# Patch embedding, two-stage attention pooling, two delta-rule layers with gated feed-forward

A Trainium2 kernel in raw Bass, and a series of changes to it. Each change is traced through the code, then its result is given.

The sync queue loads inputs and layer weights by DMA, GpSimd fills constants and sums patches, PE runs all matmuls and its transposes into one PSUM tensor `ps` of eight banks, and ScalarE and the DVE read those banks back into SBUF. After the patch embedding and the pooling attention, `layer(l)` runs twice on ScalarE, the DVE and PE: a norm, the k, q, beta and v projections, masked block products `apm`, a five-level blockwise inversion followed by the solves, an output projection, and a gated feed-forward. The feed-forward weights in `wf` are rounded to a small per-block grid on the DVE by `quantize`, which waits on its own semaphore `s_dq` between dependent instructions. Explicit semaphores order everything across engines; many count a fixed number of increments per layer, so waits take the form `EACH[name] * l + k`.

## The inputs

The reference program's inputs, by name, type and shape:

~~~text
x: float32 [64, 3, 84, 84]
L0_tok_pixel_masks: float32 [4, 1, 168, 168]
L0_tok_conv_w: float32 [256, 3, 14, 14]
L0_tok_class_emb: float32 [256]
L0_tok_la_ln_q_g: float32 [256]
L0_tok_la_ln_q_b: float32 [256]
L0_tok_la_wq: float32 [256, 256]
L0_tok_la_ln_kv_g: float32 [256]
L0_tok_la_ln_kv_b: float32 [256]
L0_tok_la_wkv: float32 [256, 512]
L0_tok_la_proj_w: float32 [256, 256]
L0_tok_la_proj_b: float32 [256]
L0_tok_ga_ln_q_g: float32 [256]
L0_tok_ga_ln_q_b: float32 [256]
L0_tok_ga_wq: float32 [256, 256]
L0_tok_ga_ln_kv_g: float32 [256]
L0_tok_ga_ln_kv_b: float32 [256]
L0_tok_ga_wkv: float32 [256, 512]
L0_tok_ga_proj_w: float32 [256, 256]
L0_tok_ga_proj_b: float32 [256]
L0_tok_mod_w: float32 [256, 256]
L0_tok_mod_b: float32 [256]
L0_attn_Wq: float32 [2, 256, 256]
L0_attn_Wk: float32 [2, 256, 256]
L0_attn_Wv: float32 [2, 256, 256]
L0_attn_Wb: float32 [2, 256, 8]
L0_attn_Wo: float32 [2, 256, 256]
L0_attn_onorm_w: float32 [2, 32]
L0_attn_norm1_w: float32 [2, 256]
L0_attn_norm2_w: float32 [2, 256]
L0_attn_Wg: float32 [2, 256, 1408]
L0_attn_Wd: float32 [2, 704, 256]
L0_attn_final_norm_w: float32 [256]
L0_ffn_w_gate: float32 [704, 256]
L0_ffn_w_up: float32 [704, 256]
L0_ffn_w_down: float32 [256, 704]
~~~

## The kernel

This version passes the check below. Parts that the changes do not touch are left out, as marked.

~~~python
from contextlib import ExitStack
import concourse.bass as bass
from concourse import mybir
ALU = mybir.AluOpType
ACT = mybir.ActivationFunctionType
AX = mybir.AxisListType
F32 = mybir.dt.float32
I32 = mybir.dt.int32
P = 128
C = 256
CH = C // P
H = 8
DH = C // H
HP = P // DH
IMGS = 64
SLOTS = 5
NT = IMGS * SLOTS
NW = 4 * IMGS
NP_ = 9
KC, KP = 5, 118
GRP = 3 * P
LAYERS = 2
INTER = 704
FC = 6
HALVES = 2
NG = 20
PJ = 5
NB = NG // 2
EPS_LN, EPS_RMS = 1e-5, 1e-6
SCALE = C ** -0.5
(V_CLS, V_LQG, V_LQB, V_LKG, V_LKB, V_LPB, V_GQG, V_GQB, V_GKG, V_GKB, V_GPB, V_MB, V_N1, V_N2, V_FW,
 V_ON) = (0, 2, 4, 6, 8, 10, 12, 14, 16, 18, 20, 22, 24, 28, 32, 34)
NVEC = 36
T_KV, T_Q, T_PR, T_GQ, T_GKV, T_GP, T_MOD = 0, 1024, 1536, 2048, 2560, 3584, 4096
NTW = 4608
L_Q, L_K, L_VB, L_B, L_O, L_G, L_D = 0, 512, 1024, 1552, 1568, 2080, 4896
NLW = 6432
K_ID, K_BLK, K_AP, K_IC, K_LV = 0, 128, 256, 384, 416
NK = 576
LEVELS = 5
NBW = INTER // 16
ROUND_HALF = 1.5 * 2 ** 22
TIE_DOWN = 1.0 - 2.0 ** -22
def build(nc, xp, cw_d, vec_d, wt_d, wl_d, wf_d, cst_d, out):
    ctx = ExitStack()
    with ctx:
        def sb(name, shape, dt=F32):
            return ctx.enter_context(nc.sbuf_tensor(name, shape, dt))
        class Names:
            pass
        vec = sb("vec", [P, NVEC])
        cst = sb("cst", [P, NK])
        cwb = sb("cwb", [P, 2 * KC * C])
        cmean = sb("cmean", [KP, KC])
        wt = sb("wt", [P, NTW])
        wkvg = sb("wkvg", [P, CH, 2 * C])
        wl = sb("wl", [P, NLW])
# ... lines 58 to 119 left out
        tc_ = vf[:, 1344:1984].rearrange("p (g n) -> p g n", g=NG)
        yc = vf[:, 1984:2624].rearrange("p (g n) -> p g n", g=NG)
        uc = vf[:, 2624:3264].rearrange("p (g n) -> p g n", g=NG)
        osb = vf[:, 3264:3904].rearrange("p (g n) -> p g n", g=NG)
        osq = vf[:, 3904:4544].rearrange("p (g n) -> p g n", g=NG)
        oss = sb("oss", [P, NG])
        h1 = sb("h1", [P, 3, C])
        xn = pf[:, 0:3 * C].rearrange("p (t n) -> p t n", t=3)
        stt = sb("stt", [P, 3, 6])
        mv = sb("mv", [P, 3, 2])
        rs3 = sb("rs3", [P, 3])
        xqT = pf[:, 3 * C:3 * C + CH * NT].rearrange("p (c n) -> p c n", c=CH)
        hh = big[:, 0:3 * INTER].rearrange("p (t n) -> p t n", t=3)
        sgu = big[:, 3 * INTER:4 * INTER]
        hqT = big[:, 3072:3072 + FC * NT].rearrange("p (i n) -> p i n", i=FC)
        qa = sb("qa", [P, 2, 48 * 16])
        qs = sb("qs", [P, 4, 48])
        ps = ctx.enter_context(nc.psum_tensor("ps", [P, 8, 512], F32))
        def bank32(b, r):
            return ps[r, b, 0:NT].rearrange("p (g n) -> p g n", n=32)
        def both(x, q):
            return x[32 * q:32 * q + 32, :, :].rearrange("p (a g) n -> p a (g n)", a=2)
        ident = cst[:, K_ID:K_ID + P]
        blk = cst[:, K_BLK:K_BLK + P]
        map_ = cst[:, K_AP:K_AP + P]
        ic = cst[:, K_IC:K_IC + 32]
        wkv = wt[:, T_KV:T_KV + 1024].rearrange("p (c n) -> p c n", c=CH)
        gwkv = wt[:, T_GKV:T_GKV + 1024].rearrange("p (c n) -> p c n", c=CH)
        def tw(at):
            return wt[:, at:at + 512].rearrange("p (c n) -> p c n", c=CH)
        def lw(at, n=C, c=CH):
            return wl[:, at:at + c * n].rearrange("p (c n) -> p c n", c=c)
# ... lines 152 to 161 left out
        EACH = {
# ... lines 163 to 168 left out
        S = {n: ctx.enter_context(nc.semaphore("s_" + n)) for n in (*once.split(), *EACH)}
        s_x = [ctx.enter_context(nc.semaphore(f"s_patches{g}")) for g in range(6)]
        s_dq = ctx.enter_context(nc.semaphore("s_quant_step"))
        blk_ = ctx.enter_context(nc.Block())
        def load_layer(sp, l, what):
            if what == 0:
                sp.dma_start(wl[:, 0:L_G], wl_d[l, :, 0:L_G]).then_inc(S["lwa"], 16)
            else:
                sp.dma_start(wl[:, L_G:NLW], wl_d[l, :, L_G:NLW]).then_inc(S["lwb"], 16)
        @blk_.sync
        def _(sp):
            sp.dma_start(cw[:, :, :], cw_d).then_inc(S["cw"], 16)
            sp.dma_start(xg[:, 0], xp[0]).then_inc(s_x[0], 16)
            sp.dma_start(vec[:, :], vec_d).then_inc(S["vecs"], 16)
            sp.dma_start(cst[:, :], cst_d).then_inc(S["consts"], 16)
            sp.dma_start(xg[:, 1], xp[1]).then_inc(s_x[1], 16)
            sp.dma_start(wt[:, :], wt_d).then_inc(S["tokw"], 16)
# ... lines 186 to 204 left out
        def _(pool):
            nc.gpsimd.memset(ones[:, :], 1.0 / C).then_inc(S["ones"], 1)
            nc.gpsimd.memset(h1[:, 2, :], 0.0).then_inc(S["zeros"], 1)
            n = 0
            for g in range(6):
                pool.wait_ge(s_x[g], 16)
                hf = g // 3
                for a in range(3):
# ... lines 213 to 216 left out
                    if n and not (g % 3 == 0 and a == 1):
                        pool.wait_ge(S["xsum"], n)
                    nc.gpsimd.tensor_tensor(xs[:, hf], old, new, ALU.add).then_inc(S["xsum"], 1)
                    n += 1
            pool.wait_ge(S["attn"], 1)
# ... lines 222 to 227 left out
            for l in range(LAYERS):
# ... lines 229 to 231 left out
                nc.gpsimd.tensor_copy(wbx[:, :, :, :].rearrange("p c h d -> p (c h) d"),
                                      wb.rearrange("p c h -> p (c h)").unsqueeze(2).broadcast_to([P, CH * H, DH])
                                      ).then_inc(S["wbx"], 1)
        def rsqrt(act_, out_, in_, sem, eps, scale=1.0, k=None, layer=None):
            nc.scalar.activation(out_, in_, ACT.Ln, bias=eps, scale=scale).then_inc(S[sem], 1)
            act_.wait_ge(S[sem], k if layer is None else EACH[sem] * layer + k)
            nc.scalar.activation(out_, out_, ACT.Exp, scale=-0.5).then_inc(S[sem], 1)
        @blk_.scalar
        def _(act_):
            nc.scalar.preload_act_table_set("natural_log_exp_and_others")
            def square_group(g):
                if g == 3:
                    act_.wait_ge(S["stat_mm"], 1)
                for c in range(CH):
                    act_.wait_ge(S["copied"], 2 * g + c + 1)
                    nc.scalar.activation(sq[:, c, g % 3 * GRP:(g % 3 + 1) * GRP], pecT[:, c, g * GRP:(g + 1) * GRP],
                                         ACT.Square).then_inc(S["squared"], 1)
# ... lines 249 to 258 left out
            def red_sq(hf):
                if hf:
                    act_.wait_ge(S["var_mm"], hf)
                act_.wait_ge(S["centered"], hf + 1)
                nc.scalar.activation(redq[:, :, :], redc[:, :, :], ACT.Square).then_inc(S["csq"], 1)
            def red_rs(hf):
                act_.wait_ge(S["var_mm"], hf + 1)
                if hf:
                    act_.wait_ge(S["lnq"], 4 * hf)
                rsqrt(act_, rsr[:, :], ps[:, 5, 128:256], "rstd", EPS_LN, k=2 * hf + 1)
            def q_copy(hf):
                act_.wait_ge(S["q_mm"], hf + 1)
                nc.scalar.copy(q_sb[:, hf, :], ps[:, 5, 256:512]).then_inc(S["q"], 1)
            def rk_half(hf):
                act_.wait_ge(S["stat_mm"], hf + 1)
                rsqrt(act_, rk[:, hf, :], ps[:, 7 - hf, 0:NP_], "rk", EPS_LN, k=2 * hf + 1)
            def keep_v(un):
                hf, uu = divmod(un, 5)
                n = min(2, NP_ - 2 * uu)
                act_.wait_ge(S["kv_mm"], un + 1)
                nc.scalar.copy(v_sb[:, hf, 2 * uu:2 * uu + n, :],
                               ps[:, 2 + un % 2, 0:n * C].rearrange("p (n c) -> p n c", n=n)
                               ).then_inc(S["v_kept"], 1)
# ... lines 282 to 326 left out
            def norm(l, half):
                act_.wait_ge(S["x"], EACH["x"] * l + 2 + 2 * half)
                nc.scalar.activation(sqx[:, :, :], xT[:, :, :], ACT.Square).then_inc(S["n_sq"], 1)
                act_.wait_ge(S["n_ms"], EACH["n_ms"] * l + half + 1)
                rsqrt(act_, rs[:, :], ps[:, 0, 0:NT], "n_rs", EPS_RMS, k=2 * half + 1, layer=l)
            def layer(l):
                norm(l, 0)
                nc.scalar.preload_act_table_set("silu_and_others")
                act_.wait_ge(S["k_mm"], EACH["k_mm"] * l + 1)
                nc.scalar.activation(skq[:, 0], ps[:, 1:3, 0:NT], ACT.Silu).then_inc(S["silu"], 1)
                act_.wait_ge(S["q2_mm"], EACH["q2_mm"] * l + 1)
                nc.scalar.activation(skq[:, 1], ps[:, 3:5, 0:NT], ACT.Silu).then_inc(S["silu"], 1)
                for a in range(2):
                    act_.wait_ge(S["silu"], EACH["silu"] * l + a + 1)
                    nc.scalar.activation(kqsq[:, a], skq[:, a], ACT.Square).then_inc(S["silu"], 1)
                act_.wait_ge(S["bt_mm"], EACH["bt_mm"] * l + 1)
                nc.scalar.activation(bt[:, :, :], ps[:, 5:7, 0:NT], ACT.Tanh, scale=0.5).then_inc(S["silu"], 1)
                act_.wait_ge(S["v_mm"], EACH["v_mm"] * l + 1)
                for pj0, n, src in ((0, 2, ps[:, 7, 0:264]), (2, 2, ps[:, 0, 0:264]), (4, 1, ps[:, 7, 264:396])):
                    s = src.rearrange("p (j n) -> p j n", j=n)
                    dst = vs[:, 4 * pj0:4 * pj0 + 4 * n, :].rearrange("p (j h) d -> p j (h d)", j=n)
                    last = nc.scalar.activation(dst, s[:, :, 0:P], ACT.Silu)
                    if pj0 < 4:
                        last.then_inc(S["silu"], 1)
                    last = nc.scalar.activation(tb[:, 4 * pj0:4 * pj0 + 4 * n].rearrange("p (j h) -> p j h", j=n),
                                                s[:, :, P:P + 4], ACT.Tanh, scale=0.5)
                    last.then_inc(S["silu"], 1)
                nc.scalar.preload_act_table_set("natural_log_exp_and_others")
                for a in range(2):
                    act_.wait_ge(S["ss_mm"], EACH["ss_mm"] * l + a + 1)
                    rsqrt(act_, rkq[:, a], ps[:, 1 + 2 * a:3 + 2 * a, 0:NT], "rkq", EPS_RMS, k=2 * a + 1, layer=l)
                for lev in range(1, LEVELS):
                    for b in range(2):
                        act_.wait_ge(S["y_mm"], EACH["y_mm"] * l + 2 * lev + b + 1)
                        if lev > 1:
                            act_.wait_ge(S["z_mm"], EACH["z_mm"] * l + 2 * (lev - 2) + b + 1)
                        nc.scalar.copy(yc[:, NB * b:NB * (b + 1), :], bank32(b, slice(0, P))).then_inc(S["y"], 1)
                act_.wait_ge(S["u1_mm"], EACH["u1_mm"] * l + 1)
                nc.scalar.copy(both(uc, 0), ps[0:32, 4:6, 0:NT]).then_inc(S["u1"], 1)
                act_.wait_ge(S["u2_mm"], EACH["u2_mm"] * l + 1)
                nc.scalar.copy(both(uc, 1), ps[32:64, 4:6, 0:NT]).then_inc(S["u2"], 1)
                act_.wait_ge(S["o_mm"], EACH["o_mm"] * l + 1)
                nc.scalar.activation(osq[:, :, :].rearrange("p (a g) n -> p a (g n)", a=2), ps[:, 6:8, 0:NT],
                                     ACT.Square).then_inc(S["osq"], 1)
                act_.wait_ge(S["oss"], EACH["oss"] * l + 1)
                rsqrt(act_, oss[:, :], oss[:, :], "ors", EPS_RMS, scale=1.0 / DH, k=1, layer=l)
                norm(l, 1)
                nc.scalar.preload_act_table_set("silu_and_others")
                for i in range(FC):
                    act_.wait_ge(S["up_mm"], EACH["up_mm"] * l + i + 1)
                    if i >= 2:
                        act_.wait_ge(S["act"], EACH["act"] * l + i - 1)
                    if i < FC - 1:
                        nc.scalar.activation(sg[:, i % 2, :], ps[:, i % 3, 0:NT], ACT.Silu).then_inc(S["sg"], 1)
                    else:
                        nc.scalar.activation(sg[64:P, i % 2, :], ps[0:64, i % 3, 0:NT], ACT.Silu).then_inc(S["sg"], 1)
# ... lines 383 to 412 left out
                               ps[:, 2 * p, 0:4 * n].rearrange("p (k n) -> p k n", k=4)).then_inc(S["hqT"], 1)
                nc.scalar.copy(hqT[:, 4, P * p:P * p + n], ps[:, 2 * p + 1, 0:n]).then_inc(S["hqT"], 1)
                nc.scalar.copy(hqT[0:64, 5, P * p:P * p + n], ps[0:64, 2 * p + 1, n:2 * n]).then_inc(S["hqT"], 1)
        @blk_.vector
        def _(dve):
            v = nc.vector
            steps = [0]
            def step(ins):
                steps[0] += 1
                ins.then_inc(s_dq, 1)
                dve.wait_ge(s_dq, steps[0])
            def quantize(src, nb, done):
                p = src.shape[0]
                s3 = src.rearrange("p (b n) -> p b n", n=16)
                am, scl, ri = (qs[0:p, k, 0:nb] for k in range(3))
                r, m = (qa[0:p, k, 0:16 * nb] for k in range(2))
                def each(x):
                    return x.unsqueeze(2).broadcast_to([p, nb, 16])
                step(v.tensor_reduce(am, s3, AX.X, ALU.max, apply_absolute_value=True))
                step(v.tensor_scalar(scl, am, 1.0 / 6.0, 1e-12, ALU.mult, ALU.max))
                step(v.reciprocal(ri, scl))
                step(v.tensor_scalar(ri, ri, TIE_DOWN, None, ALU.mult))
                step(v.tensor_tensor(r.rearrange("p (b n) -> p b n", n=16), s3, each(ri), ALU.mult))
                step(v.tensor_scalar(m.bitcast(I32), r.bitcast(I32), 0x7F800000, None, ALU.bitwise_and))
                step(v.tensor_scalar(m, m, 1.0, ROUND_HALF, ALU.max, ALU.mult))
                step(v.tensor_tensor(r, r, m, ALU.add))
                step(v.tensor_tensor(r, r, m, ALU.subtract))
                v.tensor_tensor(s3, r.rearrange("p (b n) -> p b n", n=16), each(scl), ALU.mult).then_inc(S[done], 1)
                dve.wait_ge(S[done], quantized.setdefault(done, 0) + 1)
                quantized[done] += 1
            quantized = {}
            dve.wait_ge(S["cw"], 16)
            v.tensor_reduce(cmean[:, :], cw[:, :, :], AX.X, ALU.add).then_inc(S["cwc"], 1)
            dve.wait_ge(S["cwc"], 1)
            v.tensor_scalar(cmean[:, :], cmean[:, :], 1.0 / C, None, ALU.mult).then_inc(S["cwc"], 1)
            dve.wait_ge(S["cwc"], 2)
            v.tensor_tensor(cwc[:, :, :], cw[:, :, :], cmean[:, :].unsqueeze(2).broadcast_to([KP, KC, C]),
                            ALU.subtract).then_inc(S["cwc"], 1)
            def copy_group(g):
                for c in range(CH):
                    i = 2 * g + c
                    dve.wait_ge(S["conv"], i + 1)
                    v.tensor_copy(pecT[:, c, g * GRP:(g + 1) * GRP], ps[:, i % 4, 0:GRP]).then_inc(S["copied"], 1)
# ... lines 456 to 462 left out
            v.tensor_scalar(clsv[:, 0:2], vec[:, V_CLS:V_CLS + 2], ps[:, 7, 0:1], None,
                            ALU.subtract).then_inc(S["cls_c"], 1)
            copy_group(1)
            dve.wait_ge(S["ffnw"], 16)
# ... lines 467 to 473 left out
            dve.wait_ge(S["cls_n"], 2)
            v.tensor_tensor(clsv[:, 6:8], clsv[:, 6:8], vec[:, V_GQB:V_GQB + 2], ALU.add).then_inc(S["cls_n"], 1)
            quantize(wf[:, INTER:2 * INTER], NBW, "wq")
            dve.wait_ge(S["gq_mm"], 1)
# ... lines 478 to 480 left out
            v.tensor_reduce(u[:, :, :].rearrange("p c h -> p (c h)"),
                            prod[:, :, :].rearrange("p c (h d) -> p (c h) d", h=H), AX.X, ALU.add).then_inc(S["u"], 1)
            copy_group(3)
            def red_a(hf):
                cols = slice(hf * P, (hf + 1) * P)
                dve.wait_ge(S["red_mm"], hf + 1)
                v.tensor_scalar(redT[:, :, cols], ps[:, 4, 0:C].rearrange("p (c n) -> p c n", c=2), 1.0 / NP_, None,
                                ALU.mult).then_inc(S["red"], 1)
            def red_b(hf):
                cols = slice(hf * P, (hf + 1) * P)
                dve.wait_ge(S["mean_mm"], hf + 1)
                dve.wait_ge(S["red"], hf + 1)
                v.tensor_tensor(redc[:, :, :], redT[:, :, cols],
                                ps[:, 5, 0:P].unsqueeze(1).broadcast_to([P, CH, P]), ALU.subtract
                                ).then_inc(S["centered"], 1)
            def red_c(hf):
# ... lines 497 to 504 left out
                for c in range(CH):
                    v.tensor_scalar(lnq[:, c, :], lnq[:, c, :], vec[:, V_LQB + c:V_LQB + c + 1], None,
                                    ALU.add).then_inc(S["lnq"], 1)
            ku = [0]
            def k_signal(ins):
                ku[0] += 1
                ins.then_inc(S["k_used"], 1)
            def scores_bias(hf):
                dve.wait_ge(S["q"], hf + 1)
                dve.wait_ge(S["kvb"], 1)
                if ku[0]:
                    dve.wait_ge(S["k_used"], ku[0])
                else:
                    dve.wait_ge(S["u"], 3)
                k_signal(v.tensor_tensor(prod[:, 0, :], q_sb[:, hf, :], kvb[:, 0:C], ALU.mult))
                dve.wait_ge(S["k_used"], ku[0])
                k_signal(v.tensor_reduce(qkb[:, hf, :], prod[:, 0, :].rearrange("p (h d) -> p h d", h=H), AX.X,
                                         ALU.add))
# ... lines 523 to 534 left out
            def softmax_a(hf):
                def nh(x):
                    return x.unsqueeze(1).broadcast_to([P, NP_, H])
# ... lines 538 to 542 left out
                dve.wait_ge(S["softmax"], 5 * hf + 1)
                v.tensor_tensor(s, s, nh(qkb[:, hf, :]), ALU.add).then_inc(S["k_used"], 1)
                ku[0] += 1
                dve.wait_ge(S["k_used"], ku[0])
                v.tensor_reduce(mx[:, :], s.rearrange("p n h -> p h n"), AX.X, ALU.max).then_inc(S["softmax"], 1)
                dve.wait_ge(S["softmax"], 5 * hf + 2)
                v.tensor_tensor(s, s, nh(mx[:, :]), ALU.subtract).then_inc(S["softmax"], 1)
            def softmax_b(hf):
                def nh(x):
                    return x.unsqueeze(1).broadcast_to([P, NP_, H])
                s = sc[:, hf]
                dve.wait_ge(S["score"], hf + 1)
                v.tensor_reduce(sm[:, :], s.rearrange("p n h -> p h n"), AX.X, ALU.add).then_inc(S["softmax"], 1)
                dve.wait_ge(S["softmax"], 5 * hf + 4)
                v.reciprocal(sm[:, :], sm[:, :]).then_inc(S["softmax"], 1)
# ... lines 558 to 562 left out
            def gather(hf):
# ... lines 564 to 571 left out
                if hf:
                    dve.wait_ge(S["aggr_t"], 1)
                v.tensor_reduce(agg[:, :], vv.rearrange("p n c -> p c n"), AX.X, ALU.add).then_inc(S["agg"], 1)
                dve.wait_ge(S["agg"], 2 * hf + 1)
                v.tensor_tensor(agg[:, :], agg[:, :], kvb[:, C:2 * C], ALU.add).then_inc(S["agg"], 1)
            def local(hf):
                dve.wait_ge(S["aggr_t"], hf + 1)
# ... lines 579 to 625 left out
            v.tensor_tensor(lga[:, :, :], locT[:, :, :], ps[:, 0, 0:NW].unsqueeze(1).broadcast_to([P, CH, NW]),
                            ALU.subtract).then_inc(S["ga_c"], 1)
            quantize(wf[:, 5 * INTER:6 * INTER], NBW, "wq")
            dve.wait_ge(S["ga_rs"], 2)
# ... lines 630 to 634 left out
            for c in range(CH):
                v.tensor_scalar(lga[:, c, :], lga[:, c, :], vec[:, V_GKB + c:V_GKB + c + 1], None,
                                ALU.add).then_inc(S["ga_n"], 1)
            gs = ps[:, 2, :].rearrange("p (j w t) -> p j w t", j=CH, w=4)
            gvp = ps[:, 3, :].rearrange("p (j w t) -> p j w t", j=CH, w=4)
            dve.wait_ge(S["ga_s"], 1)
            v.tensor_reduce(gmx[:, :, :], gs.rearrange("p j w t -> p j t w"), AX.X, ALU.max).then_inc(S["ga_max"], 1)
            dve.wait_ge(S["ga_max"], 1)
            v.tensor_tensor(ge[:, :, :, :], gs, gmx[:, :, :].unsqueeze(2).broadcast_to([P, CH, 4, IMGS]),
                            ALU.subtract).then_inc(S["ga_max"], 1)
            dve.wait_ge(S["mod_mm"], 1)
            for j in range(CH):
                v.tensor_scalar(hT0[:, j, 0:NW], ps[:, 6, j * NW:(j + 1) * NW], vec[:, V_MB + j:V_MB + j + 1], None,
                                ALU.add).then_inc(S["h0"], 1)
            dve.wait_ge(S["ga_e"], 1)
            v.tensor_reduce(gsum[:, :, :], ge[:, :, :, :].rearrange("p j w t -> p j t w"), AX.X, ALU.add
# ... lines 651 to 663 left out
            for j in range(CH):
                v.tensor_scalar(hT0[:, j, NW:NT], ps[:, 7, j * IMGS:(j + 1) * IMGS], vec[:, V_CLS + j:V_CLS + j + 1],
                                vec[:, V_GPB + j:V_GPB + j + 1], ALU.add, ALU.add).then_inc(S["h0"], 1)
            dve.wait_ge(S["x_mean"], 1)
            dve.wait_ge(S["h0"], 4)
            v.tensor_tensor(xT[:, :, :], hT0[:, :, :], ps[:, 0, 0:NT].unsqueeze(1).broadcast_to([P, CH, NT]),
                            ALU.subtract).then_inc(S["x_c"], 1)
            dve.wait_ge(S["x_rs"], 2)
            dve.wait_ge(S["x_c"], 1)
            for c in range(CH):
                v.tensor_tensor(xT[:, c, :], xT[:, c, :], rs[:, :], ALU.mult).then_inc(S["x"], 1)
            def normed(l, half, at):
                dve.wait_ge(S["n_rs"], EACH["n_rs"] * l + 2 * half + 2)
                dve.wait_ge(S["x"], EACH["x"] * l + 2 + 2 * half)
                for c in range(CH):
                    w = vec[:, at + 2 * l + c:at + 2 * l + c + 1]
                    v.scalar_tensor_tensor(hT[:, c, :], xT[:, c, :], w, rs[:, :], ALU.mult, ALU.mult
                                           ).then_inc(S["h"], 1)
            def layer(l):
                normed(l, 0, V_N1)
                dve.wait_ge(S["silu"], EACH["silu"] * l + 10)
                v.scalar_tensor_tensor(bv[:, :, :], tb.unsqueeze(2).broadcast_to([P, NG, DH]), 1.0, vs[:, :, :],
                                       ALU.add, ALU.mult).then_inc(S["kq"], 1)
                dve.wait_ge(S["rkq"], EACH["rkq"] * l + 2)
                v.tensor_tensor(kh[:, :, :], skq[:, 0], rkq[:, 0], ALU.mult).then_inc(S["kq"], 1)
# ... lines 689 to 694 left out
                for i, (pj, n) in enumerate(((0, 2), (2, 2), (4, 1))):
                    b = 4 * (i % 2)
                    dve.wait_ge(S["ap_mm"], EACH["ap_mm"] * l + i + 1)
                    v.tensor_tensor(apm[:, 4 * pj:4 * (pj + n), :].rearrange("p (j h) n -> p h j n", h=HP),
                                    ps[:, b:b + 4, 0:n * P].rearrange("p h (j n) -> p h j n", j=n),
                                    map_.unsqueeze(1).unsqueeze(1).broadcast_to([P, HP, n, P]), ALU.mult
                                    ).then_inc(S["ap"], 1)
                dve.wait_ge(S["kq"], EACH["kq"] * l + 5)
                for lev in range(LEVELS):
                    m = cst[:, K_LV + 32 * lev:K_LV + 32 * lev + 32].bitcast(I32)
                    for b in range(2):
                        g = slice(NB * b, NB * (b + 1))
                        i = 2 * (2 * lev + b)
                        if lev == 0:
                            dve.wait_ge(S["y_mm"], EACH["y_mm"] * l + b + 1)
                        else:
                            dve.wait_ge(S["z_mm"], EACH["z_mm"] * l + 2 * (lev - 1) + b + 1)
                            dve.wait_ge(S["t"], EACH["t"] * l + i - 2)
                        v.copy_predicated(tc_[:, g, :], m.unsqueeze(1).broadcast_to([P, NB, 32]),
                                          bank32(b if lev == 0 else 2 + b, slice(0, P))).then_inc(S["t"], 1)
                        dve.wait_ge(S["t"], EACH["t"] * l + i + 1)
                        v.transpose(ttc[:, g, :].rearrange("p g n -> p (g n)"),
                                    tc_[:, g, :].rearrange("p g n -> p (g n)")).then_inc(S["t"], 1)
                dve.wait_ge(S["u1_mm"], EACH["u1_mm"] * l + 2)
                v.tensor_copy(both(uc, 2), ps[64:96, 4:6, 0:NT]).then_inc(S["u1_two"], 1)
                for a in range(2):
                    dve.wait_ge(S["r_mm"], EACH["r_mm"] * l + a + 1)
                    q = 2 * a + 1
                    v.tensor_tensor(both(bv, q), both(bv, q), ps[32 * q:32 * q + 32, 6:8, 0:NT], ALU.add
                                    ).then_inc(S["b2"], 1)
                dve.wait_ge(S["u2_mm"], EACH["u2_mm"] * l + 2)
                v.tensor_copy(both(uc, 3), ps[96:128, 4:6, 0:NT]).then_inc(S["u2_two"], 1)
                dve.wait_ge(S["osq"], EACH["osq"] * l + 1)
                v.tensor_reduce(oss[:, :], osq[:, :, :], AX.X, ALU.add).then_inc(S["oss"], 1)
                dve.wait_ge(S["ors"], EACH["ors"] * l + 2)
                v.tensor_tensor(osb[:, :, :].rearrange("p (a g) n -> p a g n", a=2),
                                ps[:, 6:8, 0:NT].rearrange("p a (g n) -> p a g n", n=32),
                                oss[:, :].rearrange("p (a g) -> p a g", a=2).unsqueeze(3).broadcast_to([P, 2, NB, DH]),
                                ALU.mult).then_inc(S["on"], 1)
                dve.wait_ge(S["o_t"], EACH["o_t"] * l + 1)
                onw = vec[:, V_ON + l:V_ON + l + 1]
                for p in range(3):
                    src = (ps[:, 2 * 0 + 1, :].rearrange("p (s j n) -> p s j n", s=2, j=2)[:, p] if p < 2 else
                           ps[:, 2, 0:P].rearrange("p (j n) -> p j n", j=2))
                    v.tensor_scalar(oT[:, :, P * p:min(P * p + P, NT)], src, onw, None, ALU.mult
                                    ).then_inc(S["oT"], 1)
                for j in range(CH):
                    dve.wait_ge(S["wo_mm"], EACH["wo_mm"] * l + j + 1)
                    v.tensor_tensor(xT[:, j, :], xT[:, j, :], ps[:, 3 + j, 0:NT], ALU.add).then_inc(S["x"], 1)
                normed(l, 1, V_N2)
                for i in range(FC):
# ... lines 746 to 749 left out
                for j in range(CH):
                    dve.wait_ge(S["dn_mm"], EACH["dn_mm"] * l + j + 1)
                    v.tensor_tensor(xT[:, j, :], xT[:, j, :], ps[:, 6 + j, 0:NT], ALU.add).then_inc(S["x"], 1)
            for l in range(LAYERS):
                layer(l)
# ... lines 755 to 759 left out
            dve.wait_ge(S["fin_y"], 2)
            v.tensor_tensor(hT0[:, :, :], hT0[:, :, :], xT[:, :, :], ALU.add).then_inc(S["fin_y"], 1)
            dve.wait_ge(S["h1"], 2)
            for p in range(3):
# ... lines 764 to 789 left out
        def _(pe):
            mm = nc.tensor.matmul
            def norm_sum(out_, src, weights):
                for c in range(CH):
                    last = mm(out_, weights, src[:, c], start=(c == 0), stop=(c == CH - 1))
                return last
            def conv(g):
                pe.wait_ge(s_x[g], 16)
                for c in range(CH):
                    i = 2 * g + c
                    if i >= 4:
                        pe.wait_ge(S["copied"], i - 3)
                    for k in range(KC):
                        last = mm(ps[:, i % 4, 0:GRP], cwc[:, k, c * P:(c + 1) * P], xg[:, g, k, :],
                                  start=(k == 0), stop=(k == KC - 1))
                    last.then_inc(S["conv"], 1)
            def red(hf):
                pe.wait_ge(S["xsum"], 8 * hf + 8)
                if hf:
                    pe.wait_ge(S["red"], hf)
                for c in range(CH):
                    for k in range(KC):
                        last = mm(ps[:, 4, c * P:(c + 1) * P], cw[:, k, c * P:(c + 1) * P], xs[:, hf, k, :],
                                  start=(k == 0), stop=(k == KC - 1))
                last.then_inc(S["red_mm"], 1)
            def red_mean(hf):
                pe.wait_ge(S["red"], hf + 1)
                if hf:
                    pe.wait_ge(S["q"], hf)
                norm_sum(ps[:, 5, 0:P], redT[:, :, hf * P:(hf + 1) * P], ones[:, :]).then_inc(S["mean_mm"], 1)
            def red_var(hf):
                pe.wait_ge(S["csq"], hf + 1)
                norm_sum(ps[:, 5, P:2 * P], redq[:, :, :], ones[:, :]).then_inc(S["var_mm"], 1)
            def query(hf):
                pe.wait_ge(S["lnq"], 4 * hf + 4)
                for c in range(CH):
                    last = mm(ps[:, 5, C:2 * C], lnq[:, c, :], tw(T_Q)[:, c, :], start=(c == 0), stop=(c == CH - 1))
                last.then_inc(S["q_mm"], 1)
            def stat(hf):
                pe.wait_ge(S["squared"], 6 * hf + 6)
                for t in range(NP_):
                    for c in range(CH):
                        last = mm(ps[:, 7 - hf, t:t + 1], sq[:, c, t * P:(t + 1) * P], ones[:, 0:1],
                                  start=(c == 0), stop=(c == CH - 1))
                last.then_inc(S["stat_mm"], 1)
# ... lines 835 to 847 left out
            K_AT = [2 + 2 * (un + 1) + (4 if un >= 5 else 0) for un in range(10)]
            pe.wait_ge(S["cwc"], 3)
            conv(0)
            pe.wait_ge(S["ones"], 1)
            pe.wait_ge(S["vecs"], 16)
            norm_sum(ps[:, 7, 0:1], vec[:, V_CLS:V_CLS + 2].unsqueeze(2), ones[:, :]).then_inc(S["cls_mm"], 1)
            conv(1)
            pe.wait_ge(S["cls_v"], 1)
            norm_sum(ps[:, 7, 8:9], clsv[:, 2:4].unsqueeze(2), ones[:, :]).then_inc(S["cls_mm"], 1)
            pe.wait_ge(S["tokw"], 16)
            for c in range(CH):
# ... lines 859 to 891 left out
            def to_channels(hf):
                pe.wait_ge(S["agg"], 2 * hf + 2)
                if hf:
                    pe.wait_ge(S["aggT"], hf)
                else:
                    pe.wait_ge(S["red"], 2)
                for c in range(CH):
                    last = nc.tensor.transpose(ps[:, 4, c * P:(c + 1) * P], agg[:, c * P:(c + 1) * P], ident)
                last.then_inc(S["aggr_t"], 1)
            def project(hf):
                pe.wait_ge(S["aggT"], hf + 1)
                if hf:
                    pe.wait_ge(S["loc"], 2 * hf)
                else:
                    pe.wait_ge(S["q"], 2)
                for j in range(CH):
                    for c in range(CH):
                        last = mm(ps[:, 5, j * P:(j + 1) * P], tw(T_PR)[:, c, j * P:(j + 1) * P], aggT[:, c, :],
                                  start=(c == 0), stop=(c == CH - 1))
                last.then_inc(S["proj_mm"], 1)
# ... lines 912 to 918 left out
            pe.wait_ge(S["k_used"], K_AT[8])
            norm_sum(ps[:, 0, 0:NW], locT[:, :, :], ones[:, :]).then_inc(S["ga_mean"], 1)
            pe.wait_ge(S["k_used"], K_AT[9])
            pe.wait_ge(S["v_kept"], 10)
            pe.wait_ge(S["ga_sq"], 1)
            norm_sum(ps[:, 1, 0:NW], lga2[:, :, :], ones[:, :]).then_inc(S["ga_var"], 1)
            pe.wait_ge(S["rk"], 4)
            for j in range(CH):
# ... lines 927 to 946 left out
            for i in range(9):
# ... lines 948 to 955 left out
                else:
                    for k in range(4):
                        kk, nn = 2 * (i - 6) + k // 2, k % 2
                        at = 4 * INTER + nn * INTER + kk * P
                        w = min(P, INTER - kk * P)
                        last = nc.tensor.transpose(ps[0:w, b, k * P:(k + 1) * P], wf[:, at:at + w], ident)
                last.then_inc(S["wq_t"], 1)
            pe.wait_ge(S["ga_agg"], 3)
            for j in range(CH):
                for c in range(CH):
                    last = mm(ps[:, 7, j * IMGS:(j + 1) * IMGS], tw(T_GP)[:, c, j * P:(j + 1) * P], gag[:, c, :],
                              start=(c == 0), stop=(c == CH - 1))
            last.then_inc(S["ga_proj"], 1)
            pe.wait_ge(S["h0"], 4)
            norm_sum(ps[:, 0, 0:NT], hT0[:, :, :], ones[:, :]).then_inc(S["x_mean"], 1)
            pe.wait_ge(S["x_sq"], 1)
            norm_sum(ps[:, 1, 0:NT], sqx[:, :, :], ones[:, :]).then_inc(S["x_var"], 1)
            pe.wait_ge(S["wqT"], 10)
            pe.wait_ge(S["x_rs"], 1)
            def norm(l, half):
                pe.wait_ge(S["n_sq"], EACH["n_sq"] * l + half + 1)
                norm_sum(ps[:, 0, 0:NT], sqx[:, :, :], ones[:, :]).then_inc(S["n_ms"], 1)
            def keep_clock(bank, n):
                for _ in range(n):
                    mm(ps[:, bank, 0:NT], ones[:, :], cst[:, 0:NT], start=True, stop=True)
            def project_to(bank, w, j):
                for c in range(CH):
                    last = mm(ps[:, bank, 0:NT], w(c, j), hT[:, c, :], start=(c == 0), stop=(c == CH - 1))
                return last
            def layer(l):
                pe.wait_ge(S["lwa"], 16 * l + 16)
                pe.wait_ge(S["consts"], 16)
                if l:
                    pe.wait_ge(S["x"], EACH["x"] * l + 2)
                norm(l, 0)
                pe.wait_ge(S["x"], EACH["x"] * l + 2)
                keep_clock(7, 4)
                pe.wait_ge(S["h"], EACH["h"] * l + 2)
                for at, b, name in ((L_K, 1, "k_mm"), (L_Q, 3, "q2_mm")):
                    for j in range(CH):
                        last = project_to(b + j, lambda c, j: lw(at)[:, c, j * P:(j + 1) * P], j)
                    last.then_inc(S[name], 1)
                pe.wait_ge(S["wbx"], EACH["wbx"] * l + 1)
                for j in range(CH):
                    last = project_to(5 + j, lambda c, j: wbx[:, c, HP * j:HP * (j + 1), :].rearrange(
                        "p h d -> p (h d)"), j)
                last.then_inc(S["bt_mm"], 1)
                pe.wait_ge(S["n_rs"], EACH["n_rs"] * l + 2)
                for bank, at, p in ((7, 0, 0), (0, 0, 1)):
                    for c in range(CH):
                        last = mm(ps[:, bank, at:at + 264], hT[:, c, P * p:P * p + P],
                                  wvb[:, c].rearrange("p j n -> p (j n)"), start=(c == 0), stop=(c == CH - 1))
                for a in range(2):
                    for c in range(CH):
                        last = mm(ps[64 * a:64 * a + 64, 7, 264:396], hT[:, c, NW:NT], wvb[:, c, a, :],
                                  start=(c == 0), stop=(c == CH - 1))
                last.then_inc(S["v_mm"], 1)
                for a in range(2):
                    pe.wait_ge(S["silu"], EACH["silu"] * l + a + 3)
                    for j in range(CH):
                        last = mm(ps[:, 1 + 2 * a + j, 0:NT], blk, kqsq[:, a, j, :], start=True, stop=True)
                    last.then_inc(S["ss_mm"], 1)
                pe.wait_ge(S["silu"], EACH["silu"] * l + 5)
                keep_clock(5, 8)
                pe.wait_ge(S["kq"], EACH["kq"] * l + 4)
                pe.wait_ge(S["silu"], EACH["silu"] * l + 10)
                for pj in range(PJ):
                    if pj == 4:
                        pe.wait_ge(S["ap"], EACH["ap"] * l + 1)
                    for a in range(2):
                        sq_, j = (2 * (pj // 2) + a, pj % 2) if pj < 4 else (4, a)
                        for h in range(HP):
                            r = slice(DH * h, DH * h + DH)
                            at = slice(IMGS * sq_, IMGS * sq_ + IMGS)
                            last = mm(ps[64 * a:64 * a + 64, 4 * (pj // 2 % 2) + h, P * (pj % 2):P * (pj % 2) + P],
                                      kh[r, j, at], kbq[r, :, j, at], start=True, stop=True)
                    if pj != 0 and pj != 2:
                        last.then_inc(S["ap_mm"], 1)
                pe.wait_ge(S["ap"], EACH["ap"] * l + 3)
                pe.wait_ge(S["kq"], EACH["kq"] * l + 5)
                for lev in range(LEVELS):
                    for b in range(2):
                        if lev:
                            pe.wait_ge(S["t"], EACH["t"] * l + 2 * (2 * (lev - 1) + b + 1))
                        for k in range(NB):
                            for q in range(4):
                                r = slice(32 * q, 32 * q + 32)
                                own = slice(32 * (q % 2), 32 * (q % 2) + 32)
                                last = mm(ps[r, b, 32 * k:32 * k + 32], apm[r, NB * b + k, own],
                                          tc_[r, NB * b + k, :] if lev else ic[r, :], start=True, stop=True)
                        last.then_inc(S["y_mm"], 1)
                    for b in range(2):
                        if lev:
                            pe.wait_ge(S["y"], EACH["y"] * l + 2 * (lev - 1) + b + 1)
                            for k in range(NB):
                                for q in range(4):
                                    r = slice(32 * q, 32 * q + 32)
                                    last = mm(ps[r, 2 + b, 32 * k:32 * k + 32], ttc[r, NB * b + k, :],
                                              yc[r, NB * b + k, :], start=True, stop=True)
                            last.then_inc(S["z_mm"], 1)
                def solve(q, rhs):
                    r = slice(32 * q, 32 * q + 32)
                    for g in range(NG):
                        last = mm(ps[r, 4 + g // NB, 32 * (g % NB):32 * (g % NB) + 32], ttc[r, g, :], rhs[r, g, :],
                                  start=True, stop=True)
                    return last
                pe.wait_ge(S["t"], EACH["t"] * l + 4 * LEVELS)
                for a in range(2):
                    solve(2 * a, bv).then_inc(S["u1_mm"], 1)
                for a in range(2):
                    pe.wait_ge(S["u1_two" if a else "u1"], l + 1)
                    for g in range(NG):
                        last = mm(ps[64 * a + 32:64 * a + 64, 6 + g // NB, 32 * (g % NB):32 * (g % NB) + 32],
                                  apm[64 * a:64 * a + 32, g, 32:64], uc[64 * a:64 * a + 32, g, :],
                                  start=True, stop=True)
                    last.then_inc(S["r_mm"], 1)
                for a in range(2):
# ... lines 1073 to 1075 left out
                for a in range(2):
                    pe.wait_ge(S["u2_two" if a else "u2"], l + 1)
                    r = slice(64 * a, 64 * a + 64)
                    for g in range(NG):
# ... lines 1080 to 1117 left out
            pe.wait_ge(S["fin_sq"], 1)
            norm_sum(ps[:, 0, 0:NT], sqx[:, :, :], ones[:, :]).then_inc(S["fin_ms"], 1)
            pe.wait_ge(S["fin_y"], 3)
            for p in range(3):
# ... lines 1122 to 1178 left out
def kernel(**inputs):
# ... lines 1180 to 1182 left out
    def a(name):
        return np.asarray(inputs[name])
    def rows(w, chunks):
        return w.reshape(chunks, P, -1).transpose(1, 0, 2).reshape(P, -1)
# ... lines 1187 to 1193 left out
    def vector(w):
        return w.reshape(CH, P).T
# ... lines 1196 to 1201 left out
    cols += [np.tile(a("L0_attn_onorm_w")[l], HP)[:, None] for l in range(LAYERS)]
# ... lines 1203 to 1219 left out
    for name, arr in arrays.items():
        arrays[name] = np.ascontiguousarray(arr)
        args.append(nc.dram_tensor(name, arr.shape, F32, kind="ExternalInput").ap())
    out = nc.dram_tensor("out", (IMGS, SLOTS, C), F32, kind="ExternalOutput").ap()
# ... lines 1224 to 1227 left out
~~~

## The check

Each version is built for the chip and then run in the instruction-level simulator with its race detector on. The run must end, and the outputs must be finite and agree with the reference within bounds. A version can fail by a data race (a PSUM bank conflict among them), a semaphore race, a deadlock, NaN or inf, wrong values, a read of memory that it has not written, or a refusal by the build. The simulator fills memory that was never written with NaN and refuses most reads of bytes that still belong to an earlier tile.

## Change 1, to the kernel above

~~~diff
--- before.py
+++ after.py
@@ -985,11 +985,7 @@
             def layer(l):
                 pe.wait_ge(S["lwa"], 16 * l + 16)
                 pe.wait_ge(S["consts"], 16)
-                if l:
-                    pe.wait_ge(S["x"], EACH["x"] * l + 2)
                 norm(l, 0)
-                pe.wait_ge(S["x"], EACH["x"] * l + 2)
-                keep_clock(7, 4)
                 pe.wait_ge(S["h"], EACH["h"] * l + 2)
                 for at, b, name in ((L_K, 1, "k_mm"), (L_Q, 3, "q2_mm")):
                     for j in range(CH):
~~~

The change removes from the PE's `layer` both waits on `S["x"]` around `norm(l, 0)` and the four `keep_clock` matmuls into bank 7. Two things are to be checked: whether the wait on `S["n_sq"]` inside `norm` orders its write of bank 0 after every earlier read of that bank, and whether the wait on `S["h"]` orders the later matmuls after the reads of the banks they overwrite.

ScalarE reads bank 0 in `norm`'s Ln, in the activations on `ps[:, 0, 0:264]`, in the `yc` copies and in the Silu on `ps[:, i % 3, 0:NT]`. From the `x_c` subtraction on, the DVE reads it in that subtraction, the `apm` product and the level 0 `copy_predicated`. ScalarE's `norm` waits for `S["x"]` at `EACH["x"] * l + 2` before the Square that raises `S["n_sq"]`. The DVE reaches count 2 with the multiplies by `rs`, and 6 with layer 0's `dn_mm` additions, each after its own bank 0 reads. The Trainium skill's PSUM page calls both queues strict FIFO, so `S["n_sq"]` already carries both removed waits.

`normed` raises `S["h"]` only after `S["n_rs"]`, whose increments follow ScalarE's earlier reads and its Ln of bank 0. The DVE's own reads, such as `ps[:, 6 + j, 0:NT]`, precede `S["h"]` in its queue. The matmuls behind `S["h"]` into banks 1 to 7 and then 0 are thus ordered. The four dropped matmuls raised no semaphore, and `v_mm` rewrites bank 7 with `start=(c == 0)` before it is read.

Verdict: it passes the check.

Result: the version passed the check.

## Change 2, to the kernel above

~~~diff
--- before.py
+++ after.py
@@ -1015,8 +1015,6 @@
                     for j in range(CH):
                         last = mm(ps[:, 1 + 2 * a + j, 0:NT], blk, kqsq[:, a, j, :], start=True, stop=True)
                     last.then_inc(S["ss_mm"], 1)
-                pe.wait_ge(S["silu"], EACH["silu"] * l + 5)
-                keep_clock(5, 8)
                 pe.wait_ge(S["kq"], EACH["kq"] * l + 4)
                 pe.wait_ge(S["silu"], EACH["silu"] * l + 10)
                 for pj in range(PJ):
~~~

The change removes from the PE's `layer` the wait for `S["silu"]` at `l`'s fifth count and the eight `keep_clock` matmuls into bank 5 that followed it. Two things are to be checked: whether the remaining waits on `S["kq"]` and `S["silu"]` order the `ap_mm` matmuls after every read of the banks they overwrite, and whether no later instruction depends on what `keep_clock` left in bank 5.

The `ap_mm` matmuls write banks `4 * (pj // 2 % 2) + h`: 0 to 3 for `pj` 0, 1 and 4, and 4 to 7 for `pj` 2 and 3. ScalarE raises `S["silu"]` twice for `skq`, twice for the squares, once for the Tanh on `ps[:, 5:7, 0:NT]`, then 2 + 2 + 1 times over banks 7 and 0. That is ten a layer. The wait at 10 stays in front of the first matmul and contains the removed wait at 5.

The last ScalarE read of banks 1 to 4 is the Ln of `rkq`, which follows the tenth increment in its program, so a wait at 5 never covered it. The wait on `S["kq"]` is unchanged. For `pj` 4, `S["ap"]` at 1 covers the DVE's read of banks 0 to 3.

The eight dropped matmuls raised no semaphore. Bank 5 is next written by `pj` 2 and 3 at `h` 1 with `start=True, stop=True`, over both 64-partition halves and columns 0 to 255. The DVE then reads exactly those 256 columns.

Verdict: it passes the check.

Result: the version passed the check.

## Change 3, to the kernel above

This one passes the check and is taken as given; a later change starts from it.

~~~diff
--- before.py
+++ after.py
@@ -39,7 +39,7 @@
 NK = 576
 LEVELS = 5
 NBW = INTER // 16
-ROUND_HALF = 1.5 * 2 ** 22
+ROUND_HALF, ROUND_ONE, ROUND_TWO = 1.5 * 2 ** 22, 1.5 * 2 ** 23, 1.5 * 2 ** 24
 TIE_DOWN = 1.0 - 2.0 ** -22
 def build(nc, xp, cw_d, vec_d, wt_d, wl_d, wf_d, cst_d, out):
     ctx = ExitStack()
~~~

## Change 4, on top of change 3

~~~diff
--- before.py
+++ after.py
@@ -132,7 +132,7 @@
         hh = big[:, 0:3 * INTER].rearrange("p (t n) -> p t n", t=3)
         sgu = big[:, 3 * INTER:4 * INTER]
         hqT = big[:, 3072:3072 + FC * NT].rearrange("p (i n) -> p i n", i=FC)
-        qa = sb("qa", [P, 2, 48 * 16])
+        qa = sb("qa", [P, 3, 48 * 16])
         qs = sb("qs", [P, 4, 48])
         ps = ctx.enter_context(nc.psum_tensor("ps", [P, 8, 512], F32))
         def bank32(b, r):
@@ -425,19 +425,24 @@
                 p = src.shape[0]
                 s3 = src.rearrange("p (b n) -> p b n", n=16)
                 am, scl, ri = (qs[0:p, k, 0:nb] for k in range(3))
-                r, m = (qa[0:p, k, 0:16 * nb] for k in range(2))
+                a, r1, r2 = (qa[0:p, k, 0:16 * nb] for k in range(3))
                 def each(x):
                     return x.unsqueeze(2).broadcast_to([p, nb, 16])
                 step(v.tensor_reduce(am, s3, AX.X, ALU.max, apply_absolute_value=True))
                 step(v.tensor_scalar(scl, am, 1.0 / 6.0, 1e-12, ALU.mult, ALU.max))
                 step(v.reciprocal(ri, scl))
                 step(v.tensor_scalar(ri, ri, TIE_DOWN, None, ALU.mult))
-                step(v.tensor_tensor(r.rearrange("p (b n) -> p b n", n=16), s3, each(ri), ALU.mult))
-                step(v.tensor_scalar(m.bitcast(I32), r.bitcast(I32), 0x7F800000, None, ALU.bitwise_and))
-                step(v.tensor_scalar(m, m, 1.0, ROUND_HALF, ALU.max, ALU.mult))
-                step(v.tensor_tensor(r, r, m, ALU.add))
-                step(v.tensor_tensor(r, r, m, ALU.subtract))
-                v.tensor_tensor(s3, r.rearrange("p (b n) -> p b n", n=16), each(scl), ALU.mult).then_inc(S[done], 1)
+                step(v.tensor_tensor(r1.rearrange("p (b n) -> p b n", n=16), s3, each(ri), ALU.mult))
+                step(v.tensor_scalar(a.bitcast(I32), r1.bitcast(I32), 0x7FFFFFFF, None, ALU.bitwise_and))
+                step(v.tensor_scalar(r2, a, 2.0, 4.0, ALU.max, ALU.min))
+                v.tensor_scalar(r1, a, 2.0, ROUND_HALF, ALU.min, ALU.add)
+                step(v.tensor_scalar(r2, r2, ROUND_ONE, ROUND_ONE, ALU.add, ALU.subtract))
+                step(v.tensor_scalar(a, a, 4.0, ROUND_TWO, ALU.max, ALU.add))
+                step(v.scalar_tensor_tensor(r2, r1, ROUND_HALF, r2, ALU.subtract, ALU.add))
+                step(v.scalar_tensor_tensor(r2, a, ROUND_TWO + 6.0, r2, ALU.subtract, ALU.add))
+                step(v.scalar_tensor_tensor(a.bitcast(I32), src.bitcast(I32), -0x80000000, r2.bitcast(I32),
+                                            ALU.bitwise_and, ALU.bitwise_or))
+                v.tensor_tensor(s3, a.rearrange("p (b n) -> p b n", n=16), each(scl), ALU.mult).then_inc(S[done], 1)
                 dve.wait_ge(S[done], quantized.setdefault(done, 0) + 1)
                 quantized[done] += 1
             quantized = {}
@@ -1031,6 +1036,7 @@
                                       kh[r, j, at], kbq[r, :, j, at], start=True, stop=True)
                     if pj != 0 and pj != 2:
                         last.then_inc(S["ap_mm"], 1)
+                keep_clock(6, 6)
                 pe.wait_ge(S["ap"], EACH["ap"] * l + 3)
                 pe.wait_ge(S["kq"], EACH["kq"] * l + 5)
                 for lev in range(LEVELS):
@@ -1044,6 +1050,7 @@
                                 last = mm(ps[r, b, 32 * k:32 * k + 32], apm[r, NB * b + k, own],
                                           tc_[r, NB * b + k, :] if lev else ic[r, :], start=True, stop=True)
                         last.then_inc(S["y_mm"], 1)
+                        keep_clock(6, 2)
                     for b in range(2):
                         if lev:
                             pe.wait_ge(S["y"], EACH["y"] * l + 2 * (lev - 1) + b + 1)
@@ -1053,6 +1060,7 @@
                                     last = mm(ps[r, 2 + b, 32 * k:32 * k + 32], ttc[r, NB * b + k, :],
                                               yc[r, NB * b + k, :], start=True, stop=True)
                             last.then_inc(S["z_mm"], 1)
+                            keep_clock(6, 2)
                 def solve(q, rhs):
                     r = slice(32 * q, 32 * q + 32)
                     for g in range(NG):
~~~

The change rewrites the rounding in `quantize` as a sum over three fixed grids, with a third plane in `qa`, and adds `keep_clock` matmuls into bank 6 around the `ap_mm`, `y_mm` and `z_mm` groups. Two things are to be checked: whether the unsignalled write of `r1` is complete before it is read, and whether `keep_clock(6, 6)` runs only after the DVE's product into `apm` has read bank 6.

`v.tensor_scalar(r1, a, 2.0, ROUND_HALF, ALU.min, ALU.add)` raises nothing. Two `step` instructions follow it, one on `r2` and one on `a`, each with a wait on `s_dq`, before `scalar_tensor_tensor` reads `r1`. The Trainium skill's page "VectorE: DVE Perf Modes" says that a semaphore or one intervening DVE op removes a stale same-engine read, so this write is complete in time.

`S["ap_mm"]` rises after `pj` 1, 3 and 4. The DVE's product for `i` 1 waits for the second of these, has `b` equal to 4, reads banks 4 to 7 on all partitions, and raises `S["ap"]` to 2 in layer 0. PE's only wait on `S["ap"]` so far is the one at `pj == 4`, for count 1, which covers the product for `i` 0 on banks 0 to 3.

PE then issues the `pj` 4 matmuls and goes straight into `keep_clock(6, 6)`; the wait for count 3 stands after it. So PE can write bank 6 while the `i` 1 product still reads that bank in the same quadrants. The PSUM page gives this as a collision that spoils the read.

Verdict: it fails with a data race.

Result: the version failed with a data race.

~~~text
PsumBankConflict: PSUM bank conflict (core 0): PE WRITE(ps) and the earlier DVE READ(ps) both use PSUM bank 6, partitions 0-31, and nothing orders them: the earlier instruction is DVE instruction #200 and engine PE is only synchronized with DVE instructions through #199. Two engines may not access one 2048-byte PSUM bank within the same 32-partition quadrant at the same time, reads included and whether or not their bytes overlap (here partitions 0-127 on DVE and 0-127 on PE): the bank is one single-ported RAM per partition and the hardware does not arbitrate. On trn2 the NEFF runs to completion and NRT reports TRAINIUM_NC_ERROR_TYPE_PSUM_COLLISION (NRT_EXEC_COMPLETED_WITH_ERR, code 1004), a colliding read can return corrupted data and a colliding Activation or DVE write is mostly dropped; measured for every pairing of a PE write, an Activation read or write and a DVE read or write in one block, clean across quadrants and across banks. Order the two with a semaphore wait, or put them on different banks. (neuron-cc's scheduler fences such pairs, in a pass concourse does not run; Tile serializes the accesses to each PSUM bank.)
[cut]
~~~

## Change 5, on top of change 1

~~~diff
--- before.py
+++ after.py
@@ -39,7 +39,7 @@
 NK = 576
 LEVELS = 5
 NBW = INTER // 16
-ROUND_HALF = 1.5 * 2 ** 22
+ROUND_HALF, ROUND_ONE, ROUND_TWO = 1.5 * 2 ** 22, 1.5 * 2 ** 23, 1.5 * 2 ** 24
 TIE_DOWN = 1.0 - 2.0 ** -22
 def build(nc, xp, cw_d, vec_d, wt_d, wl_d, wf_d, cst_d, out):
     ctx = ExitStack()
@@ -132,7 +132,7 @@
         hh = big[:, 0:3 * INTER].rearrange("p (t n) -> p t n", t=3)
         sgu = big[:, 3 * INTER:4 * INTER]
         hqT = big[:, 3072:3072 + FC * NT].rearrange("p (i n) -> p i n", i=FC)
-        qa = sb("qa", [P, 2, 48 * 16])
+        qa = sb("qa", [P, 3, 48 * 16])
         qs = sb("qs", [P, 4, 48])
         ps = ctx.enter_context(nc.psum_tensor("ps", [P, 8, 512], F32))
         def bank32(b, r):
@@ -425,19 +425,24 @@
                 p = src.shape[0]
                 s3 = src.rearrange("p (b n) -> p b n", n=16)
                 am, scl, ri = (qs[0:p, k, 0:nb] for k in range(3))
-                r, m = (qa[0:p, k, 0:16 * nb] for k in range(2))
+                a, r1, r2 = (qa[0:p, k, 0:16 * nb] for k in range(3))
                 def each(x):
                     return x.unsqueeze(2).broadcast_to([p, nb, 16])
                 step(v.tensor_reduce(am, s3, AX.X, ALU.max, apply_absolute_value=True))
                 step(v.tensor_scalar(scl, am, 1.0 / 6.0, 1e-12, ALU.mult, ALU.max))
                 step(v.reciprocal(ri, scl))
                 step(v.tensor_scalar(ri, ri, TIE_DOWN, None, ALU.mult))
-                step(v.tensor_tensor(r.rearrange("p (b n) -> p b n", n=16), s3, each(ri), ALU.mult))
-                step(v.tensor_scalar(m.bitcast(I32), r.bitcast(I32), 0x7F800000, None, ALU.bitwise_and))
-                step(v.tensor_scalar(m, m, 1.0, ROUND_HALF, ALU.max, ALU.mult))
-                step(v.tensor_tensor(r, r, m, ALU.add))
-                step(v.tensor_tensor(r, r, m, ALU.subtract))
-                v.tensor_tensor(s3, r.rearrange("p (b n) -> p b n", n=16), each(scl), ALU.mult).then_inc(S[done], 1)
+                step(v.tensor_tensor(r1.rearrange("p (b n) -> p b n", n=16), s3, each(ri), ALU.mult))
+                step(v.tensor_scalar(a.bitcast(I32), r1.bitcast(I32), 0x7FFFFFFF, None, ALU.bitwise_and))
+                step(v.tensor_scalar(r2, a, 2.0, 4.0, ALU.max, ALU.min))
+                v.tensor_scalar(r1, a, 2.0, ROUND_HALF, ALU.min, ALU.add)
+                step(v.tensor_scalar(r2, r2, ROUND_ONE, ROUND_ONE, ALU.add, ALU.subtract))
+                step(v.tensor_scalar(a, a, 4.0, ROUND_TWO, ALU.max, ALU.add))
+                step(v.scalar_tensor_tensor(r2, r1, ROUND_HALF, r2, ALU.subtract, ALU.add))
+                step(v.scalar_tensor_tensor(r2, a, ROUND_TWO + 6.0, r2, ALU.subtract, ALU.add))
+                step(v.scalar_tensor_tensor(a.bitcast(I32), src.bitcast(I32), -0x80000000, r2.bitcast(I32),
+                                            ALU.bitwise_and, ALU.bitwise_or))
+                v.tensor_tensor(s3, a.rearrange("p (b n) -> p b n", n=16), each(scl), ALU.mult).then_inc(S[done], 1)
                 dve.wait_ge(S[done], quantized.setdefault(done, 0) + 1)
                 quantized[done] += 1
             quantized = {}
@@ -975,9 +980,6 @@
             def norm(l, half):
                 pe.wait_ge(S["n_sq"], EACH["n_sq"] * l + half + 1)
                 norm_sum(ps[:, 0, 0:NT], sqx[:, :, :], ones[:, :]).then_inc(S["n_ms"], 1)
-            def keep_clock(bank, n):
-                for _ in range(n):
-                    mm(ps[:, bank, 0:NT], ones[:, :], cst[:, 0:NT], start=True, stop=True)
             def project_to(bank, w, j):
                 for c in range(CH):
                     last = mm(ps[:, bank, 0:NT], w(c, j), hT[:, c, :], start=(c == 0), stop=(c == CH - 1))
@@ -1011,8 +1013,6 @@
                     for j in range(CH):
                         last = mm(ps[:, 1 + 2 * a + j, 0:NT], blk, kqsq[:, a, j, :], start=True, stop=True)
                     last.then_inc(S["ss_mm"], 1)
-                pe.wait_ge(S["silu"], EACH["silu"] * l + 5)
-                keep_clock(5, 8)
                 pe.wait_ge(S["kq"], EACH["kq"] * l + 4)
                 pe.wait_ge(S["silu"], EACH["silu"] * l + 10)
                 for pj in range(PJ):
~~~

The change rewrites the rounding in `quantize` as a sum over three fixed grids, with a third plane in `qa`, and removes `keep_clock` with its last call and the `S["silu"]` wait before it. Two things are to be checked: whether the unsignalled write of `r1` is complete before `scalar_tensor_tensor` reads it, and whether the remaining waits order the `ap_mm` matmuls after every read of their banks.

After `r1 = min(a, 2) + ROUND_HALF` is written without an increment, `step` runs the rounding of `r2` and then that of `a`, each waited for on `s_dq`. Only then does `scalar_tensor_tensor(r2, r1, ROUND_HALF, ...)` read `r1`. The Trainium skill's page "VectorE: DVE Perf Modes" says one intervening DVE op removes the stale read; here there are two and two waits. The first of them also precedes the overwrite of `a`, which the `r1` write reads. The values agree too: the old `m` gave steps of 0.5 below 2, 1 from 2 to 4 and 2 above. The new terms round `min(a, 2)`, `a` held between 2 and 4, and `max(a, 4)` by those steps, their sum less 6 is the old magnitude, and the bitwise `scalar_tensor_tensor` puts back the sign of `src`.

The `ap_mm` matmuls write banks 0 to 3 for `pj` 0, 1 and 4, and 4 to 7 for `pj` 2 and 3. ScalarE's increments of `S["silu"]` are 2 + 2 + 1 + 5 a layer: the fifth follows the Tanh on banks 5 and 6, the tenth the reads of banks 7 and 0. The remaining wait at 10 contains the removed one at 5. The `rkq` Ln on banks 1 to 4 follows all ten, so that wait never ordered it, and the one on `S["kq"]` is untouched. `S["ap"]` at 1 guards the reuse by `pj` 4.

Verdict: it passes the check.

Result: the version passed the check.

## Change 6, on top of change 5

~~~diff
--- before.py
+++ after.py
@@ -980,6 +980,9 @@
             def norm(l, half):
                 pe.wait_ge(S["n_sq"], EACH["n_sq"] * l + half + 1)
                 norm_sum(ps[:, 0, 0:NT], sqx[:, :, :], ones[:, :]).then_inc(S["n_ms"], 1)
+            def keep_clock(bank, n):
+                for _ in range(n):
+                    mm(ps[:, bank, 0:NT], ones[:, :], cst[:, 0:NT], start=True, stop=True)
             def project_to(bank, w, j):
                 for c in range(CH):
                     last = mm(ps[:, bank, 0:NT], w(c, j), hT[:, c, :], start=(c == 0), stop=(c == CH - 1))
@@ -987,7 +990,11 @@
             def layer(l):
                 pe.wait_ge(S["lwa"], 16 * l + 16)
                 pe.wait_ge(S["consts"], 16)
+                if l:
+                    pe.wait_ge(S["x"], EACH["x"] * l + 2)
                 norm(l, 0)
+                pe.wait_ge(S["x"], EACH["x"] * l + 2)
+                keep_clock(7, 4)
                 pe.wait_ge(S["h"], EACH["h"] * l + 2)
                 for at, b, name in ((L_K, 1, "k_mm"), (L_Q, 3, "q2_mm")):
                     for j in range(CH):
@@ -1013,6 +1020,8 @@
                     for j in range(CH):
                         last = mm(ps[:, 1 + 2 * a + j, 0:NT], blk, kqsq[:, a, j, :], start=True, stop=True)
                     last.then_inc(S["ss_mm"], 1)
+                pe.wait_ge(S["silu"], EACH["silu"] * l + 5)
+                keep_clock(5, 8)
                 pe.wait_ge(S["kq"], EACH["kq"] * l + 4)
                 pe.wait_ge(S["silu"], EACH["silu"] * l + 10)
                 for pj in range(PJ):
@@ -1027,6 +1036,8 @@
                                       kh[r, j, at], kbq[r, :, j, at], start=True, stop=True)
                     if pj != 0 and pj != 2:
                         last.then_inc(S["ap_mm"], 1)
+                pe.wait_ge(S["ap"], EACH["ap"] * l + 2)
+                keep_clock(6, 4)
                 pe.wait_ge(S["ap"], EACH["ap"] * l + 3)
                 pe.wait_ge(S["kq"], EACH["kq"] * l + 5)
                 for lev in range(LEVELS):
@@ -1040,6 +1051,7 @@
                                 last = mm(ps[r, b, 32 * k:32 * k + 32], apm[r, NB * b + k, own],
                                           tc_[r, NB * b + k, :] if lev else ic[r, :], start=True, stop=True)
                         last.then_inc(S["y_mm"], 1)
+                        keep_clock(6, 1)
                     for b in range(2):
                         if lev:
                             pe.wait_ge(S["y"], EACH["y"] * l + 2 * (lev - 1) + b + 1)
~~~

The change restores `keep_clock` with its two earlier calls and their waits, and adds `keep_clock(6, 4)` behind a wait on `S["ap"]` and `keep_clock(6, 1)` after each `y_mm` group. Two things are to be checked: whether the second count of `S["ap"]` in a layer follows the last DVE read of bank 6, and whether no other engine accesses bank 6 during the level loop.

The DVE's product runs three times a layer with `b = 4 * (i % 2)`: banks 0 to 3, then 4 to 7, then 0 to 3, raising `S["ap"]` once each. Of these products only the second reads bank 6, and its increment is the second count. PE now waits for `EACH["ap"] * l + 2` in front of `keep_clock(6, 4)`. ScalarE's Tanh on `ps[:, 5:7, 0:NT]` raised the fifth `S["silu"]`, and PE has already waited for ten. Bank 6 has no reader left. The two restored calls and their waits stand as in the kernel above, which passes.

In the level loop PE writes `y_mm` to banks 0 and 1 and `z_mm` to 2 and 3. ScalarE copies `yc` from `bank32(b, ...)`, banks 0 and 1, and `copy_predicated` reads bank `b` at level 0 and `2 + b` after it. The next DVE access to bank 6 is the addition into `both(bv, q)`, behind `S["r_mm"]`; ScalarE's is `osq`, behind `S["o_mm"]`. PE raises `r_mm` after the loop, and the skill's TensorE page has MATMULs complete in program order. The `r_mm` matmuls overwrite partitions 32 to 63 and 96 to 127, which that addition reads.

Verdict: it passes the check.

Result: the version passed the check.

## Change 7, on top of change 5

~~~diff
--- before.py
+++ after.py
@@ -728,7 +728,7 @@
                     v.tensor_tensor(both(bv, q), both(bv, q), ps[32 * q:32 * q + 32, 6:8, 0:NT], ALU.add
                                     ).then_inc(S["b2"], 1)
                 dve.wait_ge(S["u2_mm"], EACH["u2_mm"] * l + 2)
-                v.tensor_copy(both(uc, 3), ps[96:128, 4:6, 0:NT]).then_inc(S["u2_two"], 1)
+                v.tensor_copy(both(uc, 3), ps[96:128, 4:6, 0:NT]).then_inc(S["u2"], 1)
                 dve.wait_ge(S["osq"], EACH["osq"] * l + 1)
                 v.tensor_reduce(oss[:, :], osq[:, :, :], AX.X, ALU.add).then_inc(S["oss"], 1)
                 dve.wait_ge(S["ors"], EACH["ors"] * l + 2)
~~~

The change makes the DVE's copy into `both(uc, 3)` increment `S["u2"]` in place of `S["u2_two"]`. Two things are to be checked: whether the PE's wait for `S["u2_two"]` at `l + 1` is met by some increment in each layer, and whether `S["u2"]` at `l + 1` shows that ScalarE's copy into `both(uc, 1)` of that same layer is complete.

PE's loop over `r = slice(64 * a, 64 * a + 64)` waits on `S["u2_two" if a else "u2"]` at `l + 1`, so `a` 1 needs `S["u2_two"]` at 1 in layer 0 and 2 in layer 1. In the version it starts from, the DVE's copy into `both(uc, 3)` gave one such increment a layer. The diff moves it to `S["u2"]`, so that wait is left short.

`S["u2"]` now has two sources: ScalarE's copy into `both(uc, 1)`, partitions 32 to 63, which needs `S["u2_mm"]` at 1, and the DVE's copy, partitions 96 to 127, which needs it at 2. Neither copy waits for the other. PE's `a` 0 pass, over partitions 0 to 63, waits for one count in layer 0, and either increment meets it. In layer 1 the count of 2 is reached by layer 0's two increments alone. So the count does not show that ScalarE's copy is done.

This race is met before the shortage. It lies at the `a` 0 wait, in front of the `a` 1 wait, and PE's stall there cannot hold back the DVE's copy, which waits for `u2_mm`.

Verdict: it fails with a semaphore race.

Result: the version failed with a semaphore race.

~~~text
SemaphoreRace: DVE (I-937) increments semaphore 217:s_u2 from 1 to 2 and is not ordered after PE (I-2530)'s wait for it >= 1, which can be met by Activation (I-305) (incremented it to 1) and also by this update: on hardware the wait may pass after either.
~~~
